# A change to a kernel

A Trainium2 kernel in raw Bass. Each change is traced through the code before it is run; then its result is given, and at the end why.

## The inputs

From the reference program:

~~~python
kernel_name = 'mk_vit_tower_cls_d2_tok_img512_r4_6244b1'
~~~

The reference program's inputs, by name, type and shape:

~~~text
x: float32 [32, 3, 64, 64]
cls_tok: float32 [1, 1, 128]
L0_tok_W: float32 [128, 768]
L0_tok_b: float32 [128]
L0_attn_wq: complex64 [8, 16, 16]
L0_attn_wk: complex64 [8, 16, 16]
L0_attn_wv: complex64 [8, 16, 16]
L0_attn_w1: complex64 [128, 128]
L0_attn_w2: complex64 [128, 128]
L0_attn_gn_scale: float32 [128]
L0_attn_gn_bias: float32 [128]
L0_ffn_gate_w: float32 [8, 128]
L0_ffn_gate_b: float32 [8]
L0_ffn_sw1: float32 [2, 512, 128]
L0_ffn_sb1: float32 [2, 512]
L0_ffn_sw2: float32 [2, 128, 512]
L0_ffn_sb2: float32 [2, 128]
L0_ffn_rw1: float32 [8, 512, 128]
L0_ffn_rb1: float32 [8, 512]
L0_ffn_rw2: float32 [8, 128, 512]
L0_ffn_rb2: float32 [8, 128]
L1_attn_w_qkv: float32 [128, 1536]
L1_attn_b_qkv: float32 [1536]
L1_attn_th1: float32 [8, 8]
L1_attn_th2: float32 [8, 8]
L1_attn_w_out: float32 [512, 128]
L1_attn_b_out: float32 [128]
L1_ffn_Wg: float32 [128, 32]
L1_ffn_W1: float32 [32, 128, 128]
L1_ffn_b1: float32 [32, 128]
L1_ffn_W2: float32 [32, 128, 128]
L1_ffn_b2: float32 [32, 128]
~~~

## The kernel

This version passes the check below. Parts that the changes do not touch are left out, as marked.

~~~python
from contextlib import ExitStack
import numpy as np
import concourse.bass as bass
from concourse import mybir
F32 = mybir.dt.float32
I32 = mybir.dt.int32
U32 = mybir.dt.uint32
F32R = mybir.dt.float32r
BF16 = mybir.dt.bfloat16
ALU = mybir.AluOpType
ACT = mybir.ActivationFunctionType
AX = mybir.AxisListType
B, S, D = 32, 17, 128
T = B * S
IMGS = 7
GT = IMGS * S
G = -(-T // GT)
KC = 6
H, E16 = 8, 16
EA, FF, FC = 10, 512, 4
NS = 2
ER = EA - NS
BS = 128
NB = (2 * T + ER * (BS - 1)) // BS
QUADS = NB // 4
REGION = 1024
REGION_BITS = 10
ROOMS = 64 * BS
# ... lines 29 to 35 stand in the diff
HALF = T // 2
HC = 4
EM = 32
CAP = int(np.ceil(1.25 * 2 * T / EM))
SLOTS = CAP + CAP % 2
CHUNK = 8
QS = EM // CHUNK
CW = CHUNK * SLOTS
# ... lines 44 to 54 stand in the diff
def cols(g):
    return slice(g * GT, g * GT + rows(g))
def build(nc, dram, out):
    with ExitStack() as ctx:
        def sb(name, shape, dt=F32):
            return ctx.enter_context(nc.sbuf_tensor(name, shape, dt))
        def sb_in(scope, name, shape, dt=F32):
            return scope.enter_context(nc.sbuf_tensor(name, shape, dt))
        def sem(name):
            return ctx.enter_context(nc.semaphore(name))
        ps = ctx.enter_context(nc.psum_tensor("ps", [128, 8, 512], F32))
        ident = sb("ident", [128, 128])
# ... lines 67 to 73 stand in the diff
        warm = sb("warm", [1, 1])
        sb2_all = sb("sb2_all", [GT, NS, D])
        pair_ids = sb("pair_ids", [GT, 2 * G], I32)
        spare_row = sb("spare_row", [128, NB], U32)
        result_row = sb("result_row", [128, NB], U32)
# ... lines 79 to 82 left out
        b2_all = sb("b2_all", [128, ER, D])
# ... lines 84 to 87 left out
        w_qkv = sb("w_qkv", [128, 3 * H * DH])
        b_qk = sb("b_qk", [128, 8])
        b_v = sb("b_v", [GT, H * DH])
# ... lines 91 to 98 left out
        before = sb("before", [GT, GT], BF16)
        ones = sb("ones", [GT, GT], BF16)
# ... lines 101 to 108 left out
        xn = sb("xn", [GT, G, D])
        xT = sb("xT", [128, T])
# ... lines 111 to 116 left out
        top8 = sb("top8", [GT, G, 8])
        top_i = sb("top_i", [GT, G, 8], U32)
        top_f = sb("top_f", [GT, G, 8])
        r_max = sb("r_max", [GT, G])
# ... lines 121 to 138 stand in the diff
        fallback = sb("fallback", [GT, G])
        kept = sb("kept", [GT, G])
        mix_w = sb("mix_w", [GT, H, H, S])
        mix2_w = sb("mix2_w", [HC * S, 2, H, S])
# ... lines 143 to 148 left out
        with ExitStack() as experts0:
            w1_s = sb_in(experts0, "w1_s", [128, NS, FF])
            w2_s = sb_in(experts0, "w2_s", [128, NS, FC, D])
            w_ring = sb_in(experts0, "w_ring", [128, WRING, WIDE])
# ... lines 153 to 191 left out
        with ExitStack() as hidden0:
            hid_s = sb_in(hidden0, "hid_s", [128, NS, FC, T])
            xb = sb_in(hidden0, "xb", [128, NB, RW])
            xbT = sb_in(hidden0, "xbT", [128, NB, BS])
            hid_b = sb_in(hidden0, "hid_b", [128, RING, FC, BS])
            o_sb = sb_in(hidden0, "o_sb", [128, NB, D])
# ... lines 198 to 230 left out
        w_landed = [sem(f"w_landed{s}") for s in range(WRING)]
# ... lines 232 to 235 left out
        xn_ready = sem("xn_ready")
# ... lines 237 to 240 left out
        xn_turned = sem("xn_turned")
        xT_ready = sem("xT_ready")
# ... lines 243 to 264 left out
        shifted = sem("shifted")
        exp_ready = sem("exp_ready")
        weight_ready = sem("weight_ready")
        w_turned = sem("w_turned")
# ... lines 269 to 281 stand in the diff
        block_hid = sem("block_hid")
        block_down = sem("block_down")
        block_out = sem("block_out")
        o_scattered = sem("o_scattered")
# ... lines 286 to 291 left out
        shared_added = sem("shared_added")
        first_added = sem("first_added")
        top_shifted = sem("top_shifted")
        top_exp = sem("top_exp")
# ... lines 296 to 300 left out
        v_done = sem("v_done")
        v_out = sem("v_out")
# ... lines 303 to 339 left out
        yT_ready = sem("yT_ready")
        y_turned = sem("y_turned")
        result_ready = sem("result_ready")
# ... lines 343 to 351 stand in the diff
                eng.wait_ge(loaded[n], landed[n])
        def halves(ap):
            return ap.rearrange("p (a n) -> p a n", a=2)
        @blk.sync
        def _(sp):
            def load(name, dst, src):
                sp.dma_start(dst, src).then_inc(loaded[name], 16)
            load("patch_w", patch_w[:], dram["patch_w"])
            for c in range(KC):
                sp.dma_start(patchesT[:, c, :], dram["patchesT"][:, c, :]).then_inc(patches_loaded[c], 16)
# ... lines 362 to 367 left out
            for name, tile in (("gate_w", gate_w), ("gate_b", gate_b), ("iota", iota), ("route_c", route_c),
# ... lines 369 to 372 left out
            sp.dma_start(w1_s[:], dram["w1_s"]).then_inc(shared_loaded, 16)
            sp.wait_ge(zeroed, 1)
            for at, n in [(e * REGION, 5) for e in range(ER)] + [((ER - 1) * REGION + 5 * BS, 3)]:
                sp.dma_start(rooms[at:at + n * BS, :].rearrange("(p r) d -> p (r d)", p=BS),
                             zeros[:, 0:n * RW]).then_inc(rooms_zero, 16)
            sp.dma_start(w2_s[:], dram["w2_s"]).then_inc(shared_loaded, 16)
            load("b2_all", b2_all[:].rearrange("p e d -> p (e d)"), dram["b2_all"].partition_broadcast(128))
            load("w_qkv", w_qkv[:], dram["w_qkv"])
# ... lines 381 to 389 left out
            load("router_w", router_w[:], dram["router_w"])
            load("moe_b1", moe_b1[:], dram["moe_b1"])
            load("moe_b2", moe_b2[:], dram["moe_b2"])
# ... lines 393 to 421 stand in the diff
                sp.dma_start(o_tok[0:rows(g), g, :, :], picked_rows[g * GT:g * GT + rows(g)]).then_inc(o_loaded[g], 16)
            sp.wait_ge(xn_ready, 3 * G)
            load("m1", m1[:], dram["m1"])
            load("m2", m2[:], dram["m2"])
            for g in range(G):
                sp.wait_ge(result_ready, g + 1)
                sp.dma_start(out[g * GT:g * GT + rows(g), :], ymoe[0:rows(g), g, :]).then_inc(stored, 16)
            sp.wait_ge(stored, 16 * G)
        @blk.gpsimd
        def _(pool):
            def load(name, dst, src):
                pool.dma_start(dst, src).then_inc(loaded[name], 16)
# ... lines 434 to 465 left out
            def gates(g):
                n = rows(g)
                pool.wait_ge(silu_ready, g + 1)
                nc.gpsimd.tensor_tensor(gate_s[0:n, g, :], gate[0:n, g, :], gn_scale[0:n, :],
                                        ALU.mult).then_inc(gates_ready, 1)
                nc.gpsimd.tensor_tensor(gate_o[0:n, g, :], gate[0:n, g, :], gn_bias[0:n, :],
                                        ALU.mult).then_inc(gates_ready, 1)
            def scatter(g):
# ... lines 474 to 476 left out
                for k in range(2):
                    nc.gpsimd.indirect_dma_start(
                        rooms[:], bass.IndirectOffsetOnAxis(ap=room[0:n, g, k:k + 1], axis=0),
                        xm[0:n, g, k, :], None).then_inc(scattered, 16)
            def spread_rows(b):
                pool.wait_ge(block_out, b + 1)
                nc.gpsimd.indirect_dma_start(
                    o_rows[:], bass.IndirectOffsetOnAxis(ap=result_row[:, b:b + 1], axis=0),
                    o_sb[:, b, :], None).then_inc(o_scattered, 16)
# ... lines 486 to 489 left out
            nc.gpsimd.tensor_copy(xm[:, :, :, D:D + 1].bitcast(I32).rearrange("p g k a -> p (g k) a"),
                                  pair_ids[:].unsqueeze(2)).then_inc(ids_ready, 1)
# ... lines 492 to 496 left out
            nc.gpsimd.tensor_tensor(mix_w[:].rearrange("p h g m -> p (h g) m"),
                                    th1[:].unsqueeze(2).to_broadcast([GT, H * H, S]),
                                    sel_m[:].unsqueeze(1).to_broadcast([GT, H * H, S]),
                                    ALU.mult).then_inc(mixw_ready, 1)
            nc.gpsimd.tensor_tensor(mix2_w[:].rearrange("p c h m -> p (c h) m"),
                                    th2[:].rearrange("p c h -> p (c h)").unsqueeze(2).to_broadcast([HC * S, 2 * H, S]),
                                    sel_m[0:HC * S].unsqueeze(1).to_broadcast([HC * S, 2 * H, S]),
                                    ALU.mult).then_inc(mixw_ready, 1)
# ... lines 505 to 508 left out
            pool.wait_ge(xn_ready, 4 * G)
# ... lines 510 to 512 left out
            nc.gpsimd.tensor_tensor(x_lo[:], xn[:], x_hi[:].bitcast(F32), ALU.subtract).then_inc(x_split, 1)
        @blk.scalar
        def _(act):
            def turn_out(layer, groups=range(G)):
                for g in groups:
                    act.wait_ge(xn_turned, layer * G + g + 1)
                    nc.scalar.copy(xT[:, cols(g)], ps[:, TURN_BANK[layer] + g % 2, 0:rows(g)]).then_inc(xT_ready, 1)
# ... lines 520 to 549 left out
            def head_root(g):
                n = rows(g)
                act.wait_ge(gn_inv_ready, g + 1)
                own = slice(g * H, (g + 1) * H)
                nc.scalar.activation(gn_rstd[0:n, own], gn_inv[0:n, own], ACT.Sqrt).then_inc(grstd_ready, 1)
            def z_out(g):
                act.wait_ge(z_turned, g + 1)
                nc.scalar.copy(zT[:, cols(g)], ps[:, 6, 0:rows(g)]).then_inc(zT_ready, 1)
            def deviation(g):
                act.wait_ge(aggr_ready, G + g + 1)
                nc.scalar.activation(ln_std[:, g:g + 1], mv[:, g, 1:2], ACT.Sqrt, bias=eps_col[:, 0:1]).then_inc(std_ready, 1)
            def second_copy(g):
                act.wait_ge(xn_ready, G + g + 1)
# ... lines 563 to 608 left out
            nc.scalar.activation(warm[:], eps_col[0:1, 0:1], ACT.Gelu)
            here(act, "b1_cols")
            for e in range(NS):
                for c in range(FC):
# ... lines 613 to 618 stand in the diff
                    act.wait_ge(block_down, b - RING + 1)
# ... lines 620 to 627 stand in the diff
                act.wait_ge(qk_done, u + 1)
                dst = qT[:, u, :] if u < 4 else k1T[:, u - 4, :]
                nc.scalar.activation(halves(dst), ps[:, 2 * (u % 2):2 * (u % 2) + 2, 0:HALF], ACT.Identity,
                                     bias=b_qk[:, u:u + 1]).then_inc(qk_out, 1)
            for i in range(G + 2):
# ... lines 633 to 638 left out
                if i < G:
                    n = rows(i)
                    act.wait_ge(mix_read, i + 1)
                    nc.scalar.activation(sm_e[0:n, i % 2], sm_e[0:n, i % 2], ACT.Exp).then_inc(sme_ready, 1)
# ... lines 643 to 657 left out
            nc.scalar.copy(x_hi[:], xn[:]).then_inc(x_split, 1)
            act.wait_ge(shifted, 1)
            nc.scalar.activation(probs[:], probs[:], ACT.Exp).then_inc(exp_ready, 1)
            for g in range(G):
                act.wait_ge(w_turned, g + 1)
                nc.scalar.copy(slotT[:, cols(g)], ps[0:EM, 3 + g % 4, 0:rows(g)]).then_inc(wT_ready, 1)
# ... lines 664 to 667 left out
            for g in range(G):
                act.wait_ge(w_turned, G + g + 1)
                nc.scalar.copy(weightT[0:EM, cols(g)], ps[0:EM, 3 + g % 4, 0:rows(g)]).then_inc(wT_ready, 1)
            here(act, "moe_b1")
            for q in range(QS):
# ... lines 673 to 675 left out
                for half in range(2):
                    for e in range(half, CHUNK, 2):
                        last = nc.scalar.activation(pre[:, e * SLOTS:(e + 1) * SLOTS],
                                                    ps[:, 1, e * SLOTS:(e + 1) * SLOTS], ACT.Relu,
                                                    bias=moe_b1[:, q * CHUNK + e:q * CHUNK + e + 1])
# ... lines 681 to 688 left out
        def _(dve):
            steps = [0]
            def step(ins):
                steps[0] += 1
                ins.then_inc(dve_step, 1)
                dve.wait_ge(dve_step, steps[0])
# ... lines 695 to 700 left out
            def variance(nth, g):
                dve.wait_ge(aggr_ready, nth * G + g + 1)
                nc.vector.tensor_scalar(ln_var[:, g:g + 1], mv[:, g, 1:2], EPS, None,
                                        ALU.add).then_inc(var_ready, 1)
            def normalise(nth, g):
                dve.wait_ge(rstd_ready, max(nth - 1, 0) * G + g + 1)
                nc.vector.tensor_scalar(xn[:, g, :], h[:, g, :], mv[:, g, 0:1], ln_rstd[:, g:g + 1],
                                        ALU.subtract, ALU.mult).then_inc(xn_ready, 1)
# ... lines 709 to 715 left out
            def top2(n_experts, nth):
# ... lines 717 to 737 left out
                ins = nc.vector.tensor_tensor(picked[:, :, 0:n_experts], picked[:, :, 0:n_experts],
# ... lines 739 to 761 left out
            def decayed(g):
# ... lines 763 to 765 left out
                for r in range(4):
                    dve.wait_ge(s_done, 4 * g + r + 1)
                    src = ps[0:n, r, 0:4 * GT].rearrange("p (j a n) -> p j a n", j=2, a=2)[:, :, :, 0:n]
                    nc.vector.tensor_tensor(sd[0:n, g % 2, r, :, :, 0:n], src,
                                            decay[0:n, r, :, 0:n].unsqueeze(2).to_broadcast([n, 2, 2, n]),
                                            ALU.mult).then_inc(s_out, 1)
            def heads(ap):
                return ap.rearrange("p (h e) -> p h e", h=H)
            def head_var(g):
                n = rows(g)
                own = slice(g * H, (g + 1) * H)
                dve.wait_ge(sq_ready, g + 1)
                nc.vector.tensor_reduce(gn_var[0:n, own], sq[0:n, g % 2], AX.X, ALU.add).then_inc(gvar_ready, 1)
                dve.wait_ge(gates_ready, 2 * g + 2)
                nc.vector.tensor_tensor(z[0:n, g, :], ps[0:n, 5, 0:D], gate_s[0:n, g, :],
                                        ALU.mult).then_inc(yc_gated, 1)
                dve.wait_ge(gvar_ready, g + 1)
                nc.vector.reciprocal(gn_inv[0:n, own], gn_var[0:n, own]).then_inc(gn_inv_ready, 1)
            def scale_heads(g):
# ... lines 785 to 787 left out
                nc.vector.tensor_tensor(heads(z[0:n, g, :]), heads(z[0:n, g, :]),
                                        gn_rstd[0:n, g * H:(g + 1) * H].unsqueeze(2).to_broadcast([n, H, E16]),
                                        ALU.mult).then_inc(z_scaled, 1)
            def retained(g):
                n = rows(g)
                dve.wait_ge(ret_done, g + 1)
                nc.vector.tensor_tensor(h[0:n, g, :], ps[0:n, 7, 0:D], h[0:n, g, :], ALU.add).then_inc(h_joined, 1)
            def root_inverse(g):
                dve.wait_ge(std_ready, g + 1)
                nc.vector.reciprocal(ln_rstd[:, g:g + 1], ln_std[:, g:g + 1]).then_inc(var_ready, 1)
            def normalised(g):
                n = rows(g)
                dve.wait_ge(var_ready, G + g + 1)
                nc.vector.tensor_scalar(xm[0:n, g, 0, 0:D], h[0:n, g, :], mv[0:n, g, 0:1], ln_rstd[0:n, g:g + 1],
                                        ALU.subtract, ALU.mult).then_inc(xn_ready, 1)
            def pick(g):
                n = rows(g)
                dve.wait_ge(logits_done, g + 1)
                own = ps[0:n, 2 + g % 2, 0:ER]
                step(nc.vector.max(top8[0:n, g, :], own))
                nc.vector.max_index(top_i[0:n, g, :], top8[0:n, g, :], own).then_inc(picks_ready, 1)
            def mark(g, count):
                n = rows(g)
                own = slice(g, g + count)
                shape = [n, count, 2, ER]
# ... lines 813 to 819 stand in the diff
                at = ps[0:n, 4, 0:count * ER].rearrange("p (g e) -> p g e", e=ER).unsqueeze(2).to_broadcast([n, count, 2, ER])
                step(nc.vector.tensor_tensor(room_of[0:n, 0:2 * count].rearrange("p (g k) e -> p g k e", k=2),
                                             first2[0:n, g:g + count], at, ALU.mult))
                with nc.allow_low_precision(reason="whole numbers below 2**24"):
                    nc.vector.tensor_reduce(room[0:n, g:g + count, :].rearrange("p g k -> p (g k)"), room_of[0:n, 0:2 * count],
                                            AX.X, ALU.add).then_inc(room_ready, count)
            here(dve, "iota", "gate_w")
# ... lines 827 to 863 left out
            place(0, 1)
            root_inverse(3)
            pick(1)
            normalised(3)
            aggregate(1, 4)
            pick(2)
# ... lines 870 to 891 stand in the diff
                nc.vector.tensor_reduce(block_of[:], past[:], AX.X, ALU.add).then_inc(tables_ready, 1)
            step(nc.vector.tensor_tensor(room_sum[:], room_sum[:], block_step[0:1], ALU.add))
            nc.vector.tensor_scalar(room_at[:], room_sum[:], float(ROOMS - BS), None, ALU.min).then_inc(tables_ready, 1)
            nc.vector.tensor_tensor(top_e[:], top8[:], top8[:, :, 0:1].to_broadcast([GT, G, 8]),
                                    ALU.subtract).then_inc(top_shifted, 1)
            def turned_out(b):
                dve.wait_ge(xb_turned, b + 1)
                nc.vector.tensor_copy(xbT[:, b, :], ps[:, 2 + b % 2, 0:BS]).then_inc(xbT_ready, 1)
                nc.vector.tensor_tensor(result_row[:, b:b + 1], xb[:, b, D:D + 1].bitcast(U32), spare_row[:, b:b + 1], ALU.max)
            def shared_joined(g):
                n = rows(g)
                dve.wait_ge(shared_done, g + 1)
# ... lines 904 to 914 stand in the diff
            here(dve, "b2_all")
            shared_joined(0)
            turned_out(0)
# ... lines 918 to 935 stand in the diff
                dve.wait_ge(shared_added, g + 1)
                nc.vector.scalar_tensor_tensor(h[0:n, g, :], o_tok[0:n, g, 0, :], pair_w[0:n, g, 0:1], h[0:n, g, :],
                                               ALU.mult, ALU.add).then_inc(first_added, 1)
            def pair_joined(g):
                n = rows(g)
                dve.wait_ge(first_added, g + 1)
                nc.vector.scalar_tensor_tensor(h[0:n, g, :], o_tok[0:n, g, 1, :], pair_w[0:n, g, 1:2],
                                               h[0:n, g, :], ALU.mult, ALU.add).then_inc(h_joined, 1)
# ... lines 944 to 957 left out
            dve.wait_ge(xn_ready, 3 * G)
            step(nc.vector.tensor_tensor(h[:], h[:], b_out[:].unsqueeze(1).to_broadcast([GT, G, D]), ALU.add))
            def values_out(g):
                n = rows(g)
                dve.wait_ge(v_done, g + 1)
                nc.vector.tensor_tensor(v1[0:n, g, :], ps[0:n, V_BANKS[g % 4], :], b_v[0:n, :],
                                        ALU.add).then_inc(v_out, 1)
            def mask_dots(g):
# ... lines 966 to 968 left out
                for p in range(2):
                    dve.wait_ge(dots_done, 2 * g + p + 1)
                    src = ps[0:n, p, 0:4 * GT].rearrange("p (c n) -> p c n", c=4)[:, :, 0:n]
# ... lines 972 to 982 stand in the diff
                    variance(3, i - 4)
                if i < G:
                    n = rows(i)
                    dve.wait_ge(mix_done, i + 1)
                    mixed = ps[0:n, 2, 0:H * S].rearrange("p (h m) -> p h m", h=H)
                    step(nc.vector.tensor_reduce(sm_max[0:n, i % 2], mixed, AX.X, ALU.max))
                    nc.vector.tensor_tensor(sm_e[0:n, i % 2], mixed,
                                            sm_max[0:n, i % 2].unsqueeze(2).to_broadcast([n, H, S]),
                                            ALU.subtract).then_inc(mix_read, 1)
                if i < G:
                    dve.wait_ge(sme_ready, i + 1)
                    step(nc.vector.tensor_reduce(sm_sum[0:n, i % 2], sm_e[0:n, i % 2], AX.X, ALU.add))
                    step(nc.vector.reciprocal(sm_sum[0:n, i % 2], sm_sum[0:n, i % 2]))
                    nc.vector.tensor_tensor(sm_p[0:n, i % 2], sm_e[0:n, i % 2],
                                            sm_sum[0:n, i % 2].unsqueeze(2).to_broadcast([n, H, S]),
                                            ALU.mult).then_inc(smp_ready, 1)
                if i >= 4:
                    normalise(3, i - 4)
                if i == 0:
                    values_out(3)
                    values_out(4)
                if i >= 3:
# ... lines 1005 to 1007 left out
                    nc.vector.tensor_tensor(h[0:m, g, :], ps[0:m, 6, 0:D], h[0:m, g, :],
                                            ALU.add).then_inc(h_joined, 1)
# ... lines 1010 to 1012 left out
                if 0 <= i - 1 < G:
# ... lines 1014 to 1018 left out
                    for p in range(2):
                        src = ps[0:m, 5, 0:H * S].rearrange("p (h m) -> p h m", h=H)[:, 4 * p:4 * p + 4]
                        nc.vector.tensor_tensor(
                            attn[0:m, g % 2, 4 * p:4 * p + 4, 0:m].rearrange("p h (b m) -> p h b m", m=S),
                            src.unsqueeze(2).to_broadcast([m, 4, m // S, S]),
                            block[0:m, 0:m].rearrange("p (b m) -> p b m", m=S).unsqueeze(1).to_broadcast(
                                [m, 4, m // S, S]), ALU.mult).then_inc(attn_ready, 1)
# ... lines 1026 to 1041 left out
            for rws, gs, width in spans:
                at = gs.start * EM
# ... lines 1044 to 1047 left out
            for rws, gs, width in spans:
                at = gs.start * EM
# ... lines 1050 to 1053 left out
            nc.vector.tensor_tensor(weight[:], second[:], probs[:], ALU.mult).then_inc(weight_ready, 1)
            here(dve, "slot_row", "slot_col", "own_row")
            def onehots(q, g):
# ... lines 1057 to 1061 left out
                nc.vector.tensor_tensor(
# ... lines 1063 to 1065 left out
                    ALU.is_equal).then_inc(onehot_ready, 1)
# ... lines 1067 to 1074 left out
            def slot_weights(q):
# ... lines 1076 to 1078 left out
                nc.vector.tensor_tensor(
# ... lines 1080 to 1082 left out
                    ALU.mult).then_inc(wrow_ready, 1)
            def backs(q, units):
                for u in range(8 * q + units[0], 8 * q + units[1]):
# ... lines 1086 to 1088 left out
                    nc.vector.tensor_scalar(halves(back[:, (u // 2) % 8, :])[:, u % 2],
                                            ps[0:PAIR, 4 + u % 2, 0:HALF],
                                            slot_col[:, 0:1], None, ALU.is_equal).then_inc(back_ready, 1)
# ... lines 1092 to 1136 left out
            for g in range(G):
                n = rows(g)
                dve.wait_ge(y_turned, g + 1)
                nc.vector.scalar_tensor_tensor(ymoe[0:n, g, :], ps[0:n, g, 0:D], kept[0:n, g:g + 1],
                                               h[0:n, g, :], ALU.mult, ALU.add).then_inc(result_ready, 1)
        @blk.tensor
        def _(pe):
            def mm(out_, lhsT, rhs, first=True, last=True):
                return nc.tensor.matmul(out_, lhsT, rhs, start=first, stop=last)
            def turn(ready, base, src, turned, evacuated, after=False, bank=5, banks=2, groups=range(G), between=None,
                     fill_bank=None):
                for g in groups:
                    n = rows(g)
                    pe.wait_ge(ready, base[g])
                    if g >= banks or after:
                        pe.wait_ge(evacuated[0], evacuated[1] + max(g + 1 - banks, 0))
                    nc.tensor.transpose(ps[0:src.shape[2], bank + g % banks, 0:n], src[0:n, g, :],
                                        ident[0:n, 0:n]).then_inc(turned, 1)
                    if between is not None and g >= 1:
                        between(g - 1)
                    if fill_bank is not None and g < G - 1:
                        fill(2, fill_bank)
            def turn_tokens(layer, groups=range(G), between=None):
                turn(xn_ready, [layer * G + g + 1 for g in range(G)], xn, xn_turned, (xT_ready, layer * G),
                     bank=TURN_BANK[layer], banks=2, groups=groups, between=between, fill_bank=FILL_BANK[layer])
            def fill(count, bank):
                for _ in range(count):
                    mm(ps[:, bank, :], filler[:, 0:128], filler[:])
# ... lines 1165 to 1181 left out
            pe.wait_ge(xT_ready, G)
# ... lines 1183 to 1189 left out
            def values_gates(g):
                if g >= 3:
                    pe.wait_ge(silu_ready, g - 2)
                mm(ps[0:rows(g), VG_BANKS[g], 0:3 * D], xT[:, cols(g)], w_vg[:]).then_inc(vg_done, 1)
            def scores(g):
                n = rows(g)
                for r in range(4):
                    own = slice(32 * r, 32 * r + 32)
                    if g >= 1:
                        pe.wait_ge(s_out, 4 * (g - 1) + r + 1)
                    for j in range(2):
                        dst = ps[0:n, r, 0:4 * GT].rearrange("p (j a n) -> p j a n", j=2, a=2)[:, j, :, 0:n]
                        last = mm(dst, kT[own, j, cols(g)], qT0[own, j, :, cols(g)])
                    last.then_inc(s_done, 1)
            def retain(g):
# ... lines 1205 to 1209 left out
                for j in range(2):
                    for a in range(2):
                        for r in range(4):
                            at = a * D + (4 * j + r) * E16
# ... lines 1214 to 1237 left out
            def turn_x(g):
                n = rows(g)
                pe.wait_ge(xn_ready, G + g + 1)
                if g >= 2:
                    pe.wait_ge(xT_ready, G + g - 1)
                elif g == 0:
                    pe.wait_ge(s_out, 4 * G)
                nc.tensor.transpose(ps[0:D, g % 2, 0:n], xm[0:n, g, 0, 0:D], ident[0:n, 0:n]).then_inc(xn_turned, 1)
            def retention_out(g):
# ... lines 1247 to 1252 left out
                mm(ps[0:n, 7, 0:D], zT[:, cols(g)], w_ret_out[:]).then_inc(ret_done, 1)
            def logits(layer, g, bank, w):
                n_e = w.shape[1]
                pe.wait_ge(xT_ready, layer * G + g + 1)
                mm(ps[0:rows(g), bank, g * n_e:(g + 1) * n_e], xT[:, cols(g)], w[:]).then_inc(logits_done, 1)
            def first_logits(g):
                if g >= 2:
                    pe.wait_ge(picks_ready, g - 1)
                dst = ps[0:rows(g), 2 + g % 2, 0:ER]
                mm(dst, ones_row[0:1, 0:rows(g)], gate_b[:], True, False)
                pe.wait_ge(xT_ready, G + g + 1)
                mm(dst, xT[:, cols(g)], gate_w[:], False, True).then_inc(logits_done, 1)
            def rooms_of(g, count):
                n = rows(g)
                pe.wait_ge(yT_out, G)
                if g >= 1:
                    pe.wait_ge(room_ready, g)
                pe.wait_ge(first2_ready, g + count)
                for own in range(g, g + count):
# ... lines 1272 to 1288 stand in the diff
            pe.wait_ge(q_out, 3)
            scores(0)
            values_gates(1)
            values_gates(2)
# ... lines 1293 to 1313 left out
            here(pe, "gate_w", "gate_b", "before", "ones", "room_base")
# ... lines 1315 to 1321 left out
            turn_z(4)
            first_logits(1)
            retention_out(4)
            turn_x(2)
# ... lines 1326 to 1333 stand in the diff
                if e or c >= 2:
                    pe.wait_ge(hid_ready, e * FC + (c - 1))
                for a in range(2):
                    last = mm(ps[:, 2 * (c % 2) + a, 0:HALF], w1_s[:, e, c * 128:(c + 1) * 128],
                              xT[:, a * HALF:(a + 1) * HALF])
                last.then_inc(up_done, 1)
            def shared_down(g):
                n = rows(g)
                dst = ps[0:n, SHARED_BANKS[g], 0:D]
                if g >= 2:
                    pe.wait_ge(shared_added, g - 1)
                for e in range(NS):
                    for c in range(FC):
                        last = mm(dst, hid_s[:, e, c, cols(g)], w2_s[:, e, c, :], e == 0 and c == 0,
# ... lines 1348 to 1354 stand in the diff
            def block_ups(b):
                pe.wait_ge(xbT_ready, b + 1)
                pe.wait_ge(w_landed[b % WRING], 16 * (b // WRING + 1))
                if b >= 2:
                    pe.wait_ge(block_hid, FC * (b - 1))
                for c in range(FC):
                    last = mm(ps[:, b % 2, c * BS:(c + 1) * BS],
                              w_ring[:, b % WRING, c * 128:(c + 1) * 128],
                              xbT[:, b, :])
                last.then_inc(block_up, 1)
            def block_downs(b):
                pe.wait_ge(block_hid, FC * (b + 1))
                if b >= 2:
                    pe.wait_ge(block_out, b - 1)
                for c in range(FC):
                    last = mm(ps[:, 4 + b % 2, 0:D], hid_b[:, b % RING, c, :],
                              w_ring[:, b % WRING, FF + FC + c * D:FF + FC + (c + 1) * D], c == 0, c == FC - 1)
                last.then_inc(block_down, 1)
            pe.wait_ge(xT_ready, 2 * G)
            pe.wait_ge(shared_loaded, 32)
            shared_up(0, 0)
            rooms_of(3, 2)
# ... lines 1377 to 1382 left out
            shared_down(0)
            pe.wait_ge(tables_ready, 1)
# ... lines 1385 to 1387 left out
            block_ups(0)
            for b in range(NB):
                if b + 1 < NB:
# ... lines 1391 to 1405 stand in the diff
                    pe.wait_ge(qk_out, u - 1)
                for a in range(2):
# ... lines 1408 to 1417 stand in the diff
                n = rows(g)
                if g >= 1:
                    pe.wait_ge(dots_out, 2 * g)
                for c in range(4):
                    for p in range(2):
                        last = mm(ps[0:n, p, c * GT:c * GT + n], k1T[64 * p:64 * p + 64, c, cols(g)],
                                  qT[64 * p:64 * p + 64, c, cols(g)])
# ... lines 1425 to 1452 left out
            def turn_attn(g):
                n = rows(g)
                for p in range(2):
# ... lines 1456 to 1458 left out
                    elif p == 0:
                        pe.wait_ge(v_out, G)
# ... lines 1461 to 1464 left out
            def attend(g):
# ... lines 1466 to 1469 left out
                for hh in range(H):
                    last = mm(ps[64 * (hh % 2):64 * (hh % 2) + 64, 3, (hh // 2) * GT:(hh // 2) * GT + n],
                              v1[0:n, g, hh * DH:(hh + 1) * DH], attnT[0:n, g % 2, hh // 4, hh % 4, 0:n])
                last.then_inc(pv_done, 1)
            def project(g):
                n = rows(g)
                pe.wait_ge(ao_ready, g + 1)
                if g >= 1:
                    pe.wait_ge(h_joined, 3 * G + g)
                for c in range(4):
# ... lines 1480 to 1489 stand in the diff
                if i == 0:
                    values(3)
                    values(4)
                if 0 <= i - 1 < G:
                    turn_probs(i - 1)
                if i == G + 2:
                    here(pe, "router_w")
                    turn_tokens(3, range(3))
# ... lines 1498 to 1509 left out
            turn_tokens(3, range(3, G), lambda g: logits(3, g, 7, router_w) if g >= 3 else None)
# ... lines 1511 to 1626 left out
            for g in range(G):
                nc.tensor.transpose(ps[0:rows(g), g, 0:D], yT[:, cols(g)], ident[:]).then_inc(y_turned, 1)
def lay_out(i):
# ... lines 1630 to 1652 left out
    vgw[:, 2] = parts(i["L0_attn_w1"])[:, :, 0].reshape(128, H, E16)
    a["w_proj"] = proj.reshape(128, 6, 128)
    a["w_vg"] = vgw.reshape(128, 3 * D)
    a["w_ret_out"] = parts(i["L0_attn_w2"])[:, :, 0]
    a["sign"] = np.where(np.arange(128) % 32 < E16, 1, -1).astype(f)[:, None]
    a["gn_scale"], a["gn_bias"] = i["L0_attn_gn_scale"], i["L0_attn_gn_bias"]
    gammas = (1.0 - np.exp(np.linspace(np.log(1.0 / 512.0), np.log(1.0 / 32.0), H))).astype(f)
    at = np.arange(GT)
    same = at[:, None] // S == at[None, :] // S
    late = at[None, :] - at[:, None]
    dec = [np.where(same & (late >= 0), g.astype(np.float64) ** np.maximum(late, 0), 0.0) for g in gammas]
    a["decay"] = np.stack(dec).astype(f).reshape(2, 4, GT, GT).transpose(2, 1, 0, 3)
    centre = np.zeros((4, 2, E16, 4, E16), f)
    for r in range(4):
        centre[r, 0, :, r] = np.eye(E16, dtype=f) - f(1.0 / E16)
    a["centre_w"] = centre.reshape(128, D // 2)
    a["gate_w"] = i["L0_ffn_gate_w"].T
# ... lines 1670 to 1676 stand in the diff
            GT, 2 * G))
    a["spare_row"] = (np.arange(128)[:, None] + BS * np.arange(NB)[None]).astype(np.uint32)
    a["iota"] = np.broadcast_to(np.arange(EM, dtype=f), (GT, EM))
    a["w1_s"] = i["L0_ffn_sw1"].transpose(2, 0, 1)
    a["w2_s"] = i["L0_ffn_sw2"].reshape(NS, D, FC, 128).transpose(3, 0, 2, 1)
    a["b1_cols"] = i["L0_ffn_sb1"].reshape(NS * FC, 128).T
    a["w_routed"] = np.concatenate(
        [i["L0_ffn_rw1"].transpose(2, 0, 1), i["L0_ffn_rb1"].reshape(ER, FC, 128).transpose(2, 0, 1),
         i["L0_ffn_rw2"].reshape(ER, D, FC, 128).transpose(3, 0, 2, 1).reshape(128, ER, FC * D)], axis=2)
    a["b2_all"] = i["L0_ffn_rb2"].reshape(ER * D)
    a["sb2_all"] = i["L0_ffn_sb2"].reshape(-1)
    a["w_qkv"] = i["L1_attn_w_qkv"]
    a["b_qk"] = i["L1_attn_b_qkv"][:2 * H * DH].reshape(8, 128).T
    a["b_v"] = i["L1_attn_b_qkv"][2 * H * DH:]
    a["th1"] = i["L1_attn_th1"].T.reshape(H * H)
    a["th2"] = np.repeat(i["L1_attn_th2"].T.reshape(2, HC, H), S, axis=1).transpose(1, 0, 2)
    a["sel_m"] = (at[:, None] % S == np.arange(S)).astype(f)
    a["w_out"] = i["L1_attn_w_out"].reshape(4, 128, D).transpose(1, 0, 2)
    a["b_out"] = i["L1_attn_b_out"]
    a["block"] = same.astype(f)
# ... lines 1697 to 1718 left out
    dram = {k: nc.dram_tensor("in_" + k, v.shape, mybir.dt.from_np(v.dtype), kind="ExternalInput").ap()
            for k, v in arrays.items()}
# ... lines 1721 to 1724 left out
~~~

## The check

Each version is built for the chip and then run in the instruction-level simulator with its race detector on. The run must end, and the outputs must be finite and agree with the reference within bounds. A version can fail by a data race, a semaphore race, a deadlock, NaN or inf, wrong values, a read of memory that it has not written, or a refusal by the build. The simulator fills memory that was never written with NaN and refuses most reads of bytes that still belong to an earlier tile.

## Change 1, to the kernel above

~~~diff
--- before.py
+++ after.py
@@ -29,7 +29,9 @@
 RW = D + 4
 SPARE = 16 * BS
 RING = 3
-WRING = 7
+WRING = 8
+NX = 8
+STEPS = 4
 WIDE = FF + FC + FC * D
 SHARED_BANKS = (6, 7, 6, 7, 6)
 DH = 64
@@ -44,11 +46,11 @@
 ROOM = 64
 PAIR = 2 * ROOM
 FAR = 64
-TURN_BANK = (5, 0, 5, 0)
+TURN_BANK = (5, 0, 0, 0)
 FILL_BANK = (7, None, 0, 2)
 VG_BANKS = (5, 6, 7, 5, 6)
 RSQRT_SEED = 0x5F3759DF
-V_BANKS = (4, 7, 3, 6)
+V_BANKS = (4, 7, 6, 3)
 EPS = 1e-5
 def rows(g):
     return min(GT, T - g * GT)
@@ -67,7 +69,7 @@
         gate_w = sb("gate_w", [128, ER])
         gate_b = sb("gate_b", [1, ER])
         iota = sb("iota", [GT, EM])
-        route_c = sb("route_c", [GT, 5 + ER * ER + NB])
+        route_c = sb("route_c", [GT, STEPS + ER * ER + NX])
         room_base = sb("room_base", [1, ER], BF16)
         zeros = sb("zeros", [128, 5 * RW])
         eps_col = sb("eps_col", [GT, 1])
@@ -121,18 +123,19 @@
         r_sum = sb("r_sum", [GT, G])
         weight = sb("weight", [GT, G, EM])
         first2 = sb("first2", [GT, G, 2, ER], BF16)
+        either = sb("either", [GT, G, ER], BF16)
         room_of = sb("room_of", [GT, 4, ER])
         room = sb("room", [GT, G, 2], U32)
-        over = sb("over", [GT, ER, 5])
+        over = sb("over", [GT, ER, STEPS])
         n_blocks = sb("n_blocks", [GT, ER])
         n_before = sb("n_before", [GT, ER, ER])
         start_at = sb("start_at", [GT, ER])
-        past = sb("past", [1, NB, ER - 1])
-        past_room = sb("past_room", [1, NB, ER - 1])
+        past = sb("past", [1, NX, ER - 1])
+        past_room = sb("past_room", [1, NX, ER - 1])
         room_step = sb("room_step", [1, ER - 1])
-        room_sum = sb("room_sum", [1, NB])
-        block_of = sb("block_of", [1, NB], I32)
-        room_at = sb("room_at", [1, NB], I32)
+        room_sum = sb("room_sum", [1, NX])
+        block_of = sb("block_of", [1, NX], I32)
+        room_at = sb("room_at", [1, NX], I32)
         top_e = sb("top_e", [GT, G, 8])
         e_sum = sb("e_sum", [GT, G])
         pair_w = sb("pair_w", [GT, G, 2])
@@ -269,13 +272,14 @@
         wT_ready = sem("wT_ready")
         rooms_zero = sem("rooms_zero")
         picks_ready = sem("picks_ready")
+        pick_marked = sem("pick_marked")
         first2_ready = sem("first2_ready")
         room_done = sem("room_done")
         room_ready = sem("room_ready")
         counts_done = sem("counts_done")
         tables_ready = sem("tables_ready")
         scattered = sem("scattered")
-        xb_loaded = [sem(f"xb_loaded{b}") for b in range(NB)]
+        xb_loaded = [sem(f"xb_loaded{b}") for b in range(ER)]
         xb_turned = sem("xb_turned")
         xbT_ready = sem("xbT_ready")
         block_up = sem("block_up")
@@ -343,9 +347,9 @@
         stored = sem("stored")
         rooms = nc.dram_tensor("rooms", (ROOMS, RW), F32).ap()
         o_rows = nc.dram_tensor("o_rows", (SPARE + 2 * T, D), F32).ap()
-        thresholds = route_c[:, 0:5]
-        below = route_c[:, 5:5 + ER * ER].rearrange("p (a b) -> p a b", a=ER)
-        block_step = route_c[:, 5 + ER * ER:]
+        thresholds = route_c[:, 0:STEPS]
+        below = route_c[:, STEPS:STEPS + ER * ER].rearrange("p (a b) -> p a b", a=ER)
+        block_step = route_c[:, STEPS + ER * ER:]
         blk = ctx.enter_context(nc.Block())
         def here(eng, *names):
             for n in names:
@@ -393,29 +397,20 @@
             for name, tile in (("slot_row", slot_row), ("slot_col", slot_col),
                                ("own_row", own_row)):
                 load(name, tile[:], dram[name])
-            def block_at(b):
-                return sp.value_load(room_at[0:1, b:b + 1], min_val=0, max_val=ROOMS - BS)
-            def weights_of(b, at):
+            for b in range(ER):
+                sp.dma_start(w_ring[:, b, :], dram["w_routed"][:, b, :]).then_inc(w_landed[b], 16)
+            sp.wait_ge(scattered, 16 * 2 * G)
+            for b in range(ER):
+                sp.dma_start(xb[:, b, :], rooms[b * REGION:b * REGION + BS, :]).then_inc(xb_loaded[b], 16)
+            sp.wait_ge(tables_ready, 2)
+            for b in range(ER, NB):
+                at = sp.value_load(room_at[0:1, b - ER:b - ER + 1], min_val=0, max_val=ROOMS - BS)
                 own = nc.s_assert_within(at >> REGION_BITS, 0, ER - 1,
                                          skip_runtime_bounds_check_because="rows start below ER * REGION")
-                if b >= WRING:
-                    sp.wait_ge(block_down, b - WRING + 1)
+                sp.wait_ge(block_down, b - WRING + 1)
+                sp.dma_start(xb[:, b, :], rooms[bass.ds(at, BS), :]).then_inc(xb_loaded[b - ER], 16)
                 sp.dma_start(w_ring[:, b % WRING, :], dram["w_routed"][:, bass.ds(own, 1), :].rearrange(
                     "p a f -> p (a f)")).then_inc(w_landed[b % WRING], 16)
-            def tokens_of(b, at):
-                sp.dma_start(xb[:, b, :], rooms[bass.ds(at, BS), :]).then_inc(xb_loaded[b], 16)
-            sp.wait_ge(tables_ready, 2)
-            early = []
-            for b in range(4):
-                early.append(block_at(b))
-                weights_of(b, early[b])
-            sp.wait_ge(scattered, 16 * 2 * G)
-            for b in range(4):
-                tokens_of(b, early[b])
-            for b in range(4, NB):
-                at = block_at(b)
-                tokens_of(b, at)
-                weights_of(b, at)
             sp.wait_ge(o_scattered, 16 * NB)
             picked_rows = o_rows[SPARE:, :].rearrange("(k t) d -> t k d", k=2)
             for g in range(G):
@@ -613,6 +608,9 @@
                     act.wait_ge(up_done, e * FC + (c + 1))
                     nc.scalar.activation(halves(hid_s[:, e, c]), ps[:, 2 * (c % 2):2 * (c % 2) + 2, 0:HALF],
                                          ACT.Gelu, bias=b1_cols[:, e * FC + c:e * FC + c + 1]).then_inc(hid_ready, 1)
+            act.wait_ge(top_shifted, 1)
+            nc.scalar.activation(top_e[:], top_e[:], ACT.Exp).then_inc(top_exp, 1)
+            nc.scalar.activation(warm[:], eps_col[0:1, 0:1], ACT.Gelu)
             for b in range(NB):
                 act.wait_ge(block_up, b + 1)
                 if b >= RING:
@@ -620,8 +618,6 @@
                 for c in range(FC):
                     nc.scalar.activation(hid_b[:, b % RING, c, :], ps[:, b % 2, c * BS:(c + 1) * BS], ACT.Gelu,
                                          bias=w_ring[:, b % WRING, FF + c:FF + c + 1]).then_inc(block_hid, 1)
-            act.wait_ge(top_shifted, 1)
-            nc.scalar.activation(top_e[:], top_e[:], ACT.Exp).then_inc(top_exp, 1)
             turn_out(2)
             here(act, "b_qk")
             for u in range(8):
@@ -813,7 +809,10 @@
                 dve.wait_ge(picks_ready, g + count)
                 nc.vector.tensor_tensor(first2[0:n, own], iota[0:n, 0:ER].unsqueeze(1).unsqueeze(1).to_broadcast(shape),
                                         top_i[0:n, own, 0:2].unsqueeze(3).to_broadcast(shape),
-                                        ALU.is_equal).then_inc(first2_ready, count)
+                                        ALU.is_equal).then_inc(pick_marked, count)
+                dve.wait_ge(pick_marked, g + count)
+                nc.vector.tensor_tensor(either[0:n, own], first2[0:n, own, 0, :], first2[0:n, own, 1, :],
+                                        ALU.add).then_inc(first2_ready, count)
             def place(g, count):
                 n = rows(g)
                 dve.wait_ge(room_done, g + count)
@@ -870,22 +869,22 @@
             mark(1, 2)
             root_inverse(4)
             normalised(4)
+            place(1, 2)
             pick(3)
-            place(1, 2)
             pick(4)
             mark(3, 2)
             place(3, 2)
             here(dve, "route_c")
             dve.wait_ge(counts_done, 1)
-            step(nc.vector.tensor_tensor(over[:], ps[0:GT, 5, 0:ER].unsqueeze(2).to_broadcast([GT, ER, 5]),
-                                         thresholds.unsqueeze(1).to_broadcast([GT, ER, 5]), ALU.is_gt))
+            step(nc.vector.tensor_tensor(over[:], ps[0:GT, 5, 0:ER].unsqueeze(2).to_broadcast([GT, ER, STEPS]),
+                                         thresholds.unsqueeze(1).to_broadcast([GT, ER, STEPS]), ALU.is_gt))
             step(nc.vector.tensor_reduce(n_blocks[:], over[:], AX.X, ALU.add))
             step(nc.vector.tensor_tensor(n_before[:], below, n_blocks[:].unsqueeze(1).to_broadcast([GT, ER, ER]), ALU.mult))
             step(nc.vector.tensor_reduce(start_at[:], n_before[:], AX.X, ALU.add))
             nc.vector.tensor_scalar(room_step[:], n_blocks[0:1, 0:ER - 1], -float(BS), float(REGION), ALU.mult, ALU.add)
-            step(nc.vector.tensor_tensor(past[:], start_at[0:1, 1:].unsqueeze(1).to_broadcast([1, NB, ER - 1]),
-                                         iota[0:1, 0:NB].unsqueeze(2).to_broadcast([1, NB, ER - 1]), ALU.is_le))
-            step(nc.vector.tensor_tensor(past_room[:], past[:], room_step[:].unsqueeze(1).to_broadcast([1, NB, ER - 1]),
+            step(nc.vector.tensor_tensor(past[:], start_at[0:1, 1:].unsqueeze(1).to_broadcast([1, NX, ER - 1]),
+                                         iota[0:1, 0:NX].unsqueeze(2).to_broadcast([1, NX, ER - 1]), ALU.is_le))
+            step(nc.vector.tensor_tensor(past_room[:], past[:], room_step[:].unsqueeze(1).to_broadcast([1, NX, ER - 1]),
                                          ALU.mult))
             step(nc.vector.tensor_reduce(room_sum[:], past_room[:], AX.X, ALU.add))
             with nc.allow_low_precision(reason="whole numbers below 2**24"):
@@ -904,11 +903,13 @@
                 nc.vector.tensor_tensor(h[0:n, g, :], ps[0:n, SHARED_BANKS[g], 0:D], h[0:n, g, :],
                                         ALU.add).then_inc(shared_added, 1)
             def block_biased(b):
-                own = dve.value_load(block_of[0:1, b:b + 1], min_val=0, max_val=ER - 1)
+                if b < ER:
+                    bias = b2_all[:, b, :]
+                else:
+                    own = dve.value_load(block_of[0:1, b - ER:b - ER + 1], min_val=0, max_val=ER - 1)
+                    bias = b2_all[:, bass.ds(own, 1), :].rearrange("p a d -> p (a d)")
                 dve.wait_ge(block_down, b + 1)
-                nc.vector.tensor_tensor(o_sb[:, b, :], ps[:, 4 + b % 2, 0:D],
-                                        b2_all[:, bass.ds(own, 1), :].rearrange("p a d -> p (a d)"),
-                                        ALU.add).then_inc(block_out, 1)
+                nc.vector.tensor_tensor(o_sb[:, b, :], ps[:, 4 + b % 2, 0:D], bias, ALU.add).then_inc(block_out, 1)
             step(nc.vector.tensor_tensor(sb2_all[:, 0, :], sb2_all[:, 0, :], sb2_all[:, 1, :], ALU.add))
             step(nc.vector.tensor_tensor(h[:], h[:], sb2_all[:, 0, :].unsqueeze(1).to_broadcast([GT, G, D]), ALU.add))
             dve.wait_ge(tables_ready, 1)
@@ -918,18 +919,17 @@
             turned_out(1)
             turned_out(2)
             for b in range(NB):
-                if b == NB - 1:
-                    shared_joined(1)
                 block_biased(b)
                 if b + 3 < NB:
                     turned_out(b + 3)
-            for g in range(2, G):
+                if b == 0:
+                    dve.wait_ge(top_exp, 1)
+                    step(nc.vector.tensor_reduce(e_sum[:], top_e[:], AX.X, ALU.add))
+                    step(nc.vector.reciprocal(e_sum[:], e_sum[:]))
+                    step(nc.vector.tensor_tensor(pair_w[:], top_e[:, :, 0:2], e_sum[:].unsqueeze(2).to_broadcast([GT, G, 2]),
+                                                 ALU.mult))
+            for g in range(1, G):
                 shared_joined(g)
-            dve.wait_ge(top_exp, 1)
-            step(nc.vector.tensor_reduce(e_sum[:], top_e[:], AX.X, ALU.add))
-            step(nc.vector.reciprocal(e_sum[:], e_sum[:]))
-            step(nc.vector.tensor_tensor(pair_w[:], top_e[:, :, 0:2], e_sum[:].unsqueeze(2).to_broadcast([GT, G, 2]),
-                                         ALU.mult))
             def experts_joined(g):
                 n = rows(g)
                 dve.wait_ge(o_loaded[g], 16)
@@ -972,11 +972,10 @@
                     nc.vector.tensor_tensor(dots_m[0:n, g % 2, p, :, 0:n], src,
                                             block_scaled[0:n, 0:n].unsqueeze(1).to_broadcast([n, 4, n]),
                                             ALU.mult).then_inc(dots_out, 1)
+            for g in range(3):
+                values_out(g)
             mask_dots(0)
-            values_out(0)
-            values_out(1)
             mask_dots(1)
-            values_out(2)
             for i in range(G + 3):
                 if i >= 4:
                     aggregate(3, i - 4)
@@ -1272,17 +1271,13 @@
                     dst = ps[0:n, 4, (own - g) * ER:(own - g + 1) * ER]
                     mm(dst, ones[0:1, 0:n], room_base[:], True, False)
                     for f in range(own):
-                        for k in range(2):
-                            mm(dst, ones[:, 0:n], first2[:, f, k, :], False, False)
-                    for k in range(2):
-                        last = mm(dst, before[0:n, 0:n], first2[0:n, own, k, :], False, k == 1)
+                        mm(dst, ones[:, 0:n], either[:, f, :], False, False)
+                    last = mm(dst, before[0:n, 0:n], either[0:n, own, :], False, True)
                 last.then_inc(room_done, count)
             def counts():
                 for f in range(G):
                     n = rows(f)
-                    for k in range(2):
-                        last = mm(ps[0:GT, 5, 0:ER], ones[0:n, :], first2[0:n, f, k, :],
-                                  f == 0 and k == 0, f == G - 1 and k == 1)
+                    last = mm(ps[0:GT, 5, 0:ER], ones[0:n, :], either[0:n, f, :], f == 0, f == G - 1)
                 last.then_inc(counts_done, 1)
             values_gates(0)
             pe.wait_ge(proj_out, 3)
@@ -1326,8 +1321,8 @@
             rooms_of(0, 1)
             first_logits(2)
             turn_x(3)
+            rooms_of(1, 2)
             first_logits(3)
-            rooms_of(1, 2)
             turn_x(4)
             first_logits(4)
             def shared_up(e, c):
@@ -1348,7 +1343,7 @@
                                   e == NS - 1 and c == FC - 1)
                 last.then_inc(shared_done, 1)
             def turn_block(b):
-                pe.wait_ge(xb_loaded[b], 16)
+                pe.wait_ge(xb_loaded[b % ER], 16 * (b // ER + 1))
                 if b >= 2:
                     pe.wait_ge(xbT_ready, b - 1)
                 nc.tensor.transpose(ps[:, 2 + b % 2, 0:BS], xb[:, b, 0:D], ident[:]).then_inc(xb_turned, 1)
@@ -1391,15 +1386,21 @@
                     block_ups(b + 1)
                 if b + 3 < NB:
                     turn_block(b + 3)
-                if b + 1 == NB:
-                    shared_down(1)
                 block_downs(b)
-            shared_down(2)
-            shared_down(3)
-            shared_down(4)
-            fill(4, 0)
-            turn_tokens(2)
+            for g in range(1, G):
+                shared_down(g)
+            def values(g):
+                if g >= len(V_BANKS):
+                    pe.wait_ge(v_out, g - len(V_BANKS) + 1)
+                mm(ps[0:rows(g), V_BANKS[g % 4], :], xT[:, cols(g)], w_qkv[:, 2 * H * DH:]).then_inc(v_done, 1)
             here(pe, "w_qkv", "w_out")
+            pe.wait_ge(shared_added, G)
+            for g in range(G):
+                turn(xn_ready, [2 * G + f + 1 for f in range(G)], xn, xn_turned, (xT_ready, 2 * G),
+                     bank=TURN_BANK[2], groups=(g,))
+                if 1 <= g < 4:
+                    pe.wait_ge(xT_ready, 2 * G + g)
+                    values(g - 1)
             pe.wait_ge(xT_ready, 3 * G)
             for u in range(8):
                 if u >= 2:
@@ -1408,10 +1409,6 @@
                     last = mm(ps[:, 2 * (u % 2) + a, 0:HALF], w_qkv[:, u * 128:(u + 1) * 128],
                               xT[:, a * HALF:(a + 1) * HALF])
                 last.then_inc(qk_done, 1)
-            def values(g):
-                if g >= len(V_BANKS):
-                    pe.wait_ge(v_out, g - len(V_BANKS) + 1)
-                mm(ps[0:rows(g), V_BANKS[g % 4], :], xT[:, cols(g)], w_qkv[:, 2 * H * DH:]).then_inc(v_done, 1)
             pe.wait_ge(qk_out, 8)
             pe.wait_ge(mixw_ready, 2)
             def dots(g):
@@ -1480,10 +1477,7 @@
                     last = mm(ps[0:n, 6, 0:D], aoT[:, g % 2, c, 0:n], w_out[:, c, :], c == 0, c == 3)
                 last.then_inc(proj1_done, 1)
             dots(0)
-            values(0)
-            values(1)
             dots(1)
-            values(2)
             for i in range(G + 3):
                 if i < G:
                     mix(i)
@@ -1670,7 +1664,7 @@
     a["gate_b"] = i["L0_ffn_gate_b"][None]
     less = np.arange(ER)[None, :] < np.arange(ER)[:, None]
     a["route_c"] = np.broadcast_to(np.concatenate(
-        [BS * np.arange(5), less.reshape(-1), BS * np.arange(NB)]).astype(f), (GT, 5 + ER * ER + NB))
+        [BS * np.arange(1, STEPS + 1), less.reshape(-1), BS * np.arange(1, NX + 1)]).astype(f), (GT, STEPS + ER * ER + NX))
     a["room_base"] = (REGION * np.arange(ER)).astype(f)[None]
     a["pair_ids"] = np.ascontiguousarray(
         (SPARE + T * np.arange(2)[None, None, :] + GT * np.arange(G)[None, :, None] + at[:, None, None]).astype(np.int32).reshape(
~~~

### Trace

**Step 1. The hunks in order.**
- Constants: WRING 7→8, new NX=8 and STEPS=4; TURN_BANK[2] 5→0; V_BANKS (4,7,3,6)→(4,7,6,3).
- `route_c` becomes [GT, 76]; new bf16 `either`; `over`, `past`, `past_room`, `room_sum`, `block_of`, `room_at` shrink.
- New semaphore `pick_marked`; `xb_loaded` goes from 16 semaphores to 8.
- SP: eight static weight loads issued early, eight static xb loads after `scattered`, then a dynamic loop for b=8..15.
- ACT: `top_exp` moves before the block loop, plus one more `warm` Gelu.
- - DVE: `mark` adds `either`; `place(1,2)` moves before `pick(3)`; tables use NX; the bias is static for b<8; pair weights move to b==0; `shared_joined(1)` and `values_out(0..2)` move.
- PE: `rooms_of` and `counts` read `either`; `rooms_of(1,2)` moves up; `turn_block` waits change; `shared_down(1..4)` follow the loop; values 0..2 interleave with the layer-2 turns.
- Host: `route_c` contents.

**Step 2. Are eight extra blocks enough?** T=544, G=5, ER=8, NB=(1088+1016)//128=16. An expert with c>0 tokens needs floor((c-1)/128) extra blocks. With all eight occupied the sum is at most (1088-8)/128, so 8; with fewer occupied it stays below 9. One expert holds at most 544 tokens, so 4 extras, and thresholds 128, 256, 384, 512 with `is_gt` count them. 8+8 equals NB.

**Step 3. Room arithmetic.** `room_step` is 1024-128·n for experts 0..6. For extra x owned by e the sum is 1024e-128·start[e]+128(x+1), the second block of region e when x=start[e]. Example: n=(2,0,1,...), x=2: start=(0,2,2,3,...), so e=2, and the room is 2048-256+384=2176=2·1024+128, correct. Experts with no extras share a start and are skipped. For unused x, e=7 and the offset is at least 128(1+n[7]), past the real rows. The largest value is 7168+1024=8192, clamped to 8064; 8064>>10=7. The zero loads cover region 7 entirely (5 blocks plus 3), so those ids are 0 and `spare_row` wins the max. The regions' first blocks are zeroed too, so an empty expert is harmless. The host width 4+64+8=76 matches the tile, and `iota[0:1,0:8]` fits 32 columns.

**Step 4. Can `either` change counts or be read too soon?** `mark` increments `pick_marked` by 1, 2, 2 and waits for 1, 3, 5, so the same-engine read of `first2` has its completion wait. `first2_ready` now follows `either`, and PE waits `first2_ready, g + count`. A token's two picks are distinct, so the sum is 0 or 1, exact in bf16. Full rows `either[:, f, :]` are read for f≤3 only, and `mark(3,2)` writes 119 rows of group 4. In `counts`, first is f==0 and last is f==4; DVE passed five marks before PE's `rooms_of(3,2)`. The operands are SBUF on VectorE, which is legal. The low-precision allowances printed surround reductions into integers; whether the builder checks an elementwise bf16 add is not printed, a small residue.

**Step 5. Does the swapped order lock?** PE `rooms_of(1,2)` needs `room_ready` 1 and `first2_ready` 3. DVE reaches `mark(1,2)` after `pick(2)`, which needs `first_logits(2)`, earlier on PE. PE's `turn_x(3)` needs `normalised(3)`, issued before. DVE `place(1,2)` waits `room_done` 3, supplied before `first_logits(3)`; `pick(3)` follows. `rooms_of(3,2)` waits `room_ready` 3, which protects bank 4. No cycle.

**Step 6. Early weights and shared semaphores.** Does w_ring[0..7] overlay live data? It is in the same scope as `w1_s`, which SP loads earlier without waiting for the front to finish; lines 143-148 and 153-191 are left out. The eight loads fill eight distinct slots. For b=8, SP waits `block_down` 1: PE has finished both matmul sets of block 0, and `block_downs(0)` waited for ACT's four gelus that read the bias column. For b=15 it waits 8. `w_landed[0]` is then awaited at 32.
Can b=8's increments meet PE's wait of 16 on `xb_loaded[0]`? The DMA for b=8 follows `block_down` 1, which follows that wait. PE's `turn_block(8)` runs in trip b=5, when blocks 0..4 are down, so SP is free; the last, `turn_block(15)` in trip 12, needs `block_down` 8. No deadlock and no ambiguous wait.
The static xb reads follow `scattered` ≥160, the full total, and, taken as a whole, the scatters follow all `place` calls. Dropping `tables_ready` leaves only table arithmetic unordered, and that uses other tiles. `tables_ready` 2 still precedes each `value_load`.

**Step 7. Space.** w_ring grows 4112 bytes and the tables shrink by under 1 KiB; the total cannot be formed.

**Step 8. Exp move.** DVE raises `top_shifted` after the tables; that needs `counts_done`, not the hidden-layer gelus. DVE asks for `top_exp` after `block_biased(0)`, after ACT produced it. Each dependent DVE operation is in `step`. The `warm` tile has no consumer printed, and only ACT writes it; its second write follows ACT's `up_done` waits, the later of which PE raises after `hid_ready`, so after the first write.

**Step 9. Shared banks.** `shared_down(1)` writes bank 7. `shared_down(2)` to bank 6 waits `shared_added` 1, g=3 waits 2, g=4 waits 3. DVE adds them in order after its loop. The block loop never writes banks 6 or 7.

**Step 10. Layer-2 turns and values.** Turns use banks 0 and 1, last read by ACT gelus that `block_downs(15)` awaited. g=2 waits `xT_ready` 11, g=4 waits 13, and ACT reads `TURN_BANK[2] + g % 2`, the same banks. Values 0..2 write banks 4, 7, 6 after `xT_ready` 11, 12, 13, so their columns exist. The prior readers were `block_biased(14)` and `shared_joined(3)`, `shared_joined(4)`, all before `shared_added` G. QK takes banks 0..3 after `xT_ready` 15; bank 3 is no longer used by an early value, and banks 2 and 3 were emptied before `block_ups(15)`.
DVE takes values 0..2 first; PE makes them before QK, so `mask_dots(0)` still gets its dots.

**Step 11. values(3) now in bank 3.** QK left it by `qk_out` 8. `attend` also writes bank 3, but the printed `pe.wait_ge(v_out, G)` in `turn_attn` stands ahead of it. `mix` output is in bank 2. The bank of `turn_probs` is left out; if it were 3 it would race, and no printed line shows this. values(4) waits `v_out` 1 for bank 4.

**Step 12. Weighing.** No fault is established. The riskiest new access is the reuse of w_ring and `xb_loaded` at b=8, closed by `sp.wait_ge(block_down, b - WRING + 1)`. Residual doubt lies in the omitted allocation, the hidden bank of `turn_probs`, and the bf16 add check. The forecast is a pass.

Verdict before the run: it passes the check (chance of passing: 84 in 100).

### Result

The version passed the check.

## Why change 1 passed

A near version failed with a data race:

~~~text
PsumBankConflict: PSUM bank conflict (core 0): Activation READ(ps) and the earlier PE WRITE(ps) both use PSUM bank 6, partitions 0-31, and nothing orders them: the earlier instruction is PE instruction #467 and engine Activation is only synchronized with PE instructions through #466.
Prior Instruction I-2571 :  PE Matmult wait:S[xT_ready]>=13 out=[dt.float32@ps_set+3072:[[4096, 119], [1, 512]]] in=[dt.float32@w_qkv_set+1024:[[1536, 128], [1, 512]], dt.float32@xT_set+238:[[544, 128], [1, 119]]] start_tensor_calc=True stop_tensor_calc=True tile_size=(128, 128) tile_position=(0, 0)  update:S[v_done]++1
[cut]
~~~

From that version to this one:

~~~diff
--- before.py
+++ after.py
@@ -47,5 +47,5 @@
 PAIR = 2 * ROOM
 FAR = 64
-TURN_BANK = (5, 0, 5, 0)
+TURN_BANK = (5, 0, 0, 0)
 FILL_BANK = (7, None, 0, 2)
 VG_BANKS = (5, 6, 7, 5, 6)
~~~

The easiest place to break was the new interleaving of layer-2 turns with early values. In trip g=3, PE issues the transpose of group 3 and then `values(2)` after `pe.wait_ge(xT_ready, 2 * G + g)`, that is 13. The value 13 covers ACT's copies of groups 0 to 2, not group 3's copy, which waits for `xn_turned` 14 and may still be reading.

What keeps this right is `TURN_BANK = (5, 0, 0, 0)`. The turns use banks 0 and 1, while `V_BANKS` sends values 0 to 2 to banks 4, 7 and 6.

With 5 in that place, group 3 turns in bank 5 + 3 % 2 = 6, the bank of `values(2)`. The message fits: the write is at `ps_set+3072` (6 · 512), its source is `xT_set+238` (column 2 · 119), and its wait is `S[xT_ready]>=13`. The reader is likely the group-3 copy in `turn_out(2)`, and #466 is likely its transpose. The message does not print the reader's instruction.

The rule is stated by the message: two engines on one bank and partitions need an order. The Trainium skill's PSUM page says the same per bank and quadrant. The passing version removes the shared bank, so the missing order no longer matters there. A chip run is not run.

The trace in hindsight. Step 10 decided it: it lists turns in banks 0 and 1 and values in 4, 7 and 6. It never says outright that group 3's copy is unordered with `values(2)`, and step 12 ranks the `w_ring` reuse as riskiest instead.

Step 4 is false in "DVE passed five marks": there are three `mark` calls, (0,1), (1,2) and (3,2), which bring `first2_ready` to 5.

Step 6 on scope overlap and "the scatters follow all `place` calls", and step 11 on `turn_probs`, rested on left-out lines. The pass settles for the simulator the three doubts kept open: allocation, the `turn_probs` bank and the bf16 add check.

To carry over. When matmuls are interleaved with transposes that another engine evacuates, compare each matmul's output bank with the bank of the newest transpose. The semaphore value it waits for may cover only the earlier copies.
